# Chunked recurrence of layer 0: PSUM bank placement and issue order of the state products (y, query-state, h) in the tensor engine's group loop, with the matching ScalarE and VectorE reads

A Trainium2 kernel in raw Bass, reviewed for correctness before it was run.

## The reference

~~~python
import numpy as np
import jax
import jax.numpy as jnp
def _softmax(x, axis=-1):
    return jax.nn.softmax(x, axis=axis)
def _gelu(x):
    return jax.nn.gelu(x, approximate=True)
def _silu(x):
    return jax.nn.silu(x)
def _sigmoid(x):
    return jax.nn.sigmoid(x)
def _layernorm(x, axis=-1, eps=1e-05):
    m = jnp.mean(x, axis=axis, keepdims=True)
    v = jnp.var(x, axis=axis, keepdims=True)
    return (x - m) / jnp.sqrt(v + eps)
def _scatter_add(tgt, idx, src, axis=0):
    return tgt.at[idx].add(src)
def _segment_sum(src, seg, n):
    return jax.ops.segment_sum(src, seg, n)
kernel_name = 'mk_prb_d2_jaxref_r8_79cd21'
def setup_inputs(seed: int=0):
    np.random.seed(seed)
    _w = jnp.asarray
    def _L0_attn_setup():
        import jax, jax.numpy as jnp
        import numpy as np
        B, L, D, H, DK, DV = (2, 128, 128, 16, 64, 64)
        EPS = 1e-05
        def _silu(x):
            return x * jax.nn.sigmoid(x)
        key = jax.random.key(seed)
        ks = jax.random.split(key, 16)
        w = lambda k, shp: jax.random.normal(k, shp, dtype=jnp.float32) * 0.02
        return {'hidden_states': jax.random.normal(ks[0], (B, L, D), jnp.float32), 'Wq': w(ks[1], (D, H * DK)), 'bq': jnp.zeros((H * DK,), jnp.float32), 'Wk': w(ks[2], (D, H * DK)), 'bk': jnp.zeros((H * DK,), jnp.float32), 'Wv': w(ks[3], (D, H * DV)), 'bv': jnp.zeros((H * DV,), jnp.float32), 'Wb': w(ks[4], (D, H)), 'bb': jnp.zeros((H,), jnp.float32), 'Wfd': w(ks[5], (D, H)), 'bfd': jnp.zeros((H,), jnp.float32), 'fast_decay_bias': jnp.full((H,), -1.0, jnp.float32), 'Wsd': w(ks[6], (D, H)), 'bsd': jnp.zeros((H,), jnp.float32), 'slow_decay_bias': jnp.full((H,), 2.0, jnp.float32), 'Wfg': w(ks[7], (D, H)), 'bfg': jnp.zeros((H,), jnp.float32), 'Wsg': w(ks[8], (D, H)), 'bsg': jnp.zeros((H,), jnp.float32), 'Wg': w(ks[9], (D, H * DV)), 'bg': jnp.zeros((H * DV,), jnp.float32), 'onorm_w': jnp.ones((DV,), jnp.float32), 'Wo': w(ks[10], (H * DV, D)), 'bo': jnp.zeros((D,), jnp.float32), 'resonance_flux': jnp.float32(0.05)}
    _L0_attn_in = _L0_attn_setup()
    def _L0_ffn_setup():
        import jax, jax.numpy as jnp
        import numpy as np
        BLOCK = 16
        _GRID = jnp.array([0.0, 0.5, 1.0, 1.5, 2.0, 3.0, 4.0, 6.0], dtype=jnp.float32)
        _MID = jnp.array([0.25, 0.75, 1.25, 1.75, 2.5, 3.5, 5.0], dtype=jnp.float32)
        def fp4_quant_dequant(x):
            shape = x.shape
            xb = x.reshape(shape[:-1] + (shape[-1] // BLOCK, BLOCK))
            scale = jnp.max(jnp.abs(xb), axis=-1, keepdims=True) / 6.0
            scale = jnp.maximum(scale, jnp.float32(1e-12))
            xn = xb / scale
            idx = jnp.searchsorted(_MID, jnp.abs(xn))
            q = _GRID[idx] * jnp.sign(xn) * scale
            return q.reshape(shape)
        def fp4_linear(x, w):
            xq = fp4_quant_dequant(x)
            wq = fp4_quant_dequant(w)
            return jnp.einsum('bsk,nk->bsn', xq, wq)
        key = jax.random.key(seed)
        k1, k2, k3, k4 = jax.random.split(key, 4)
        H, I = (128, 352)
        x = jax.random.normal(k1, (4, 512, H), dtype=jnp.float32)
        w_gate = jax.random.normal(k2, (I, H), dtype=jnp.float32) * 0.02
        w_up = jax.random.normal(k3, (I, H), dtype=jnp.float32) * 0.02
        w_down = jax.random.normal(k4, (H, I), dtype=jnp.float32) * 0.02
        return {'x': x, 'w_gate': w_gate, 'w_up': w_up, 'w_down': w_down}
    _L0_ffn_in = _L0_ffn_setup()
    def _L1_attn_setup():
        import jax, jax.numpy as jnp
        import numpy as np
        DIM = 128
        H = 16
        D = DIM // H
        SCALE = D ** (-0.5)
        key = jax.random.key(seed)
        ks = jax.random.split(key, 7)
        B, N = (2, 256)
        x = jax.random.normal(ks[0], (B, N, DIM), dtype=jnp.float32)
        y = jax.random.normal(ks[1], (B, N, DIM), dtype=jnp.float32)
        s = DIM ** (-0.5)
        Wq = jax.random.normal(ks[2], (DIM, DIM), dtype=jnp.float32) * s
        Wk = jax.random.normal(ks[3], (DIM, DIM), dtype=jnp.float32) * s
        Wv = jax.random.normal(ks[4], (DIM, DIM), dtype=jnp.float32) * s
        Wp = jax.random.normal(ks[5], (DIM, DIM), dtype=jnp.float32) * s
        bp = jnp.zeros((DIM,), dtype=jnp.float32)
        return {'x': x, 'y': y, 'Wq': Wq, 'Wk': Wk, 'Wv': Wv, 'Wp': Wp, 'bp': bp}
    _L1_attn_in = _L1_attn_setup()
    def _L1_ffn_setup():
        import jax, jax.numpy as jnp
        import numpy as np
        D_MODEL = 128
        D_HIDDEN = 512
        NUM_EXPERTS = 8
        B, T = (2, 256)
        key = jax.random.key(seed)
        ks = jax.random.split(key, 8)
        s = 0.02
        x = jax.random.normal(ks[0], (B, T, D_MODEL), dtype=jnp.float32)
        Wg = jax.random.normal(ks[1], (D_MODEL, NUM_EXPERTS), dtype=jnp.float32) * s
        bg = jnp.zeros((NUM_EXPERTS,), dtype=jnp.float32)
        W1 = jax.random.normal(ks[2], (NUM_EXPERTS, D_MODEL, D_HIDDEN), dtype=jnp.float32) * s
        b1 = jnp.zeros((NUM_EXPERTS, D_HIDDEN), dtype=jnp.float32)
        W2 = jax.random.normal(ks[3], (NUM_EXPERTS, D_HIDDEN, D_MODEL), dtype=jnp.float32) * s
        b2 = jnp.zeros((NUM_EXPERTS, D_MODEL), dtype=jnp.float32)
        return {'x': x, 'Wg': Wg, 'bg': bg, 'W1': W1, 'b1': b1, 'W2': W2, 'b2': b2}
    _L1_ffn_in = _L1_ffn_setup()
    _d = {'L0_attn_hidden_states': _L0_attn_in['hidden_states'], 'L0_attn_Wq': _L0_attn_in['Wq'], 'L0_attn_bq': _L0_attn_in['bq'], 'L0_attn_Wk': _L0_attn_in['Wk'], 'L0_attn_bk': _L0_attn_in['bk'], 'L0_attn_Wv': _L0_attn_in['Wv'], 'L0_attn_bv': _L0_attn_in['bv'], 'L0_attn_Wb': _L0_attn_in['Wb'], 'L0_attn_bb': _L0_attn_in['bb'], 'L0_attn_Wfd': _L0_attn_in['Wfd'], 'L0_attn_bfd': _L0_attn_in['bfd'], 'L0_attn_fast_decay_bias': _L0_attn_in['fast_decay_bias'], 'L0_attn_Wsd': _L0_attn_in['Wsd'], 'L0_attn_bsd': _L0_attn_in['bsd'], 'L0_attn_slow_decay_bias': _L0_attn_in['slow_decay_bias'], 'L0_attn_Wfg': _L0_attn_in['Wfg'], 'L0_attn_bfg': _L0_attn_in['bfg'], 'L0_attn_Wsg': _L0_attn_in['Wsg'], 'L0_attn_bsg': _L0_attn_in['bsg'], 'L0_attn_Wg': _L0_attn_in['Wg'], 'L0_attn_bg': _L0_attn_in['bg'], 'L0_attn_onorm_w': _L0_attn_in['onorm_w'], 'L0_attn_Wo': _L0_attn_in['Wo'], 'L0_attn_bo': _L0_attn_in['bo'], 'L0_attn_resonance_flux': _L0_attn_in['resonance_flux'], 'L0_ffn_w_gate': _L0_ffn_in['w_gate'], 'L0_ffn_w_up': _L0_ffn_in['w_up'], 'L0_ffn_w_down': _L0_ffn_in['w_down'], 'L1_attn_y': _L1_attn_in['y'], 'L1_attn_Wq': _L1_attn_in['Wq'], 'L1_attn_Wk': _L1_attn_in['Wk'], 'L1_attn_Wv': _L1_attn_in['Wv'], 'L1_attn_Wp': _L1_attn_in['Wp'], 'L1_attn_bp': _L1_attn_in['bp'], 'L1_ffn_Wg': _L1_ffn_in['Wg'], 'L1_ffn_bg': _L1_ffn_in['bg'], 'L1_ffn_W1': _L1_ffn_in['W1'], 'L1_ffn_b1': _L1_ffn_in['b1'], 'L1_ffn_W2': _L1_ffn_in['W2'], 'L1_ffn_b2': _L1_ffn_in['b2']}
    _x0 = _d['L0_attn_hidden_states']
    _d['L0_attn_hidden_states'] = jax.random.normal(jax.random.fold_in(jax.random.key(seed), 1), (4, 1024, 128), dtype=_x0.dtype)
    del _x0
    return _d
def reference(L0_attn_hidden_states, L0_attn_Wq, L0_attn_bq, L0_attn_Wk, L0_attn_bk, L0_attn_Wv, L0_attn_bv, L0_attn_Wb, L0_attn_bb, L0_attn_Wfd, L0_attn_bfd, L0_attn_fast_decay_bias, L0_attn_Wsd, L0_attn_bsd, L0_attn_slow_decay_bias, L0_attn_Wfg, L0_attn_bfg, L0_attn_Wsg, L0_attn_bsg, L0_attn_Wg, L0_attn_bg, L0_attn_onorm_w, L0_attn_Wo, L0_attn_bo, L0_attn_resonance_flux, L0_ffn_w_gate, L0_ffn_w_up, L0_ffn_w_down, L1_attn_y, L1_attn_Wq, L1_attn_Wk, L1_attn_Wv, L1_attn_Wp, L1_attn_bp, L1_ffn_Wg, L1_ffn_bg, L1_ffn_W1, L1_ffn_b1, L1_ffn_W2, L1_ffn_b2):
    def _L0_attn_ref(hidden_states, Wq, bq, Wk, bk, Wv, bv, Wb, bb, Wfd, bfd, fast_decay_bias, Wsd, bsd, slow_decay_bias, Wfg, bfg, Wsg, bsg, Wg, bg, onorm_w, Wo, bo, resonance_flux):
        import jax, jax.numpy as jnp
        import numpy as np
        B, L, D, H, DK, DV = (2, 128, 128, 16, 64, 64)
        EPS = 1e-05
        def _silu(x):
            return x * jax.nn.sigmoid(x)
        Bn, Ln, Dn = hidden_states.shape
        hs = hidden_states
        q = _silu(hs @ Wq + bq).reshape(Bn, Ln, H, DK).transpose(0, 2, 1, 3)
        k = _silu(hs @ Wk + bk).reshape(Bn, Ln, H, DK).transpose(0, 2, 1, 3)
        v = _silu(hs @ Wv + bv).reshape(Bn, Ln, H, DV).transpose(0, 2, 1, 3)
        beta = jax.nn.sigmoid(hs @ Wb + bb).transpose(0, 2, 1)
        fd = jax.nn.sigmoid(hs @ Wfd + bfd + fast_decay_bias).transpose(0, 2, 1)
        sd = jax.nn.sigmoid(hs @ Wsd + bsd + slow_decay_bias).transpose(0, 2, 1)
        fg = jax.nn.sigmoid(hs @ Wfg + bfg).transpose(0, 2, 1)
        sg = jax.nn.sigmoid(hs @ Wsg + bsg).transpose(0, 2, 1)
        q = q * jax.lax.rsqrt(jnp.sum(q * q, axis=-1, keepdims=True) + 1e-06)
        k = k * jax.lax.rsqrt(jnp.sum(k * k, axis=-1, keepdims=True) + 1e-06)
        xs = (q.transpose(2, 0, 1, 3), k.transpose(2, 0, 1, 3), v.transpose(2, 0, 1, 3), beta.transpose(2, 0, 1), fd.transpose(2, 0, 1), sd.transpose(2, 0, 1), fg.transpose(2, 0, 1), sg.transpose(2, 0, 1))
        S0 = jnp.zeros((Bn, H, DK, DV), hs.dtype)
        rf = resonance_flux
        def _cap(S):
            n = jnp.sqrt(jnp.sum(S * S, axis=(-2, -1), keepdims=True))
            return S / jnp.maximum(1.0, n / float(DK))
        def step(carry, x):
            S_f, S_s = carry
            qt, kt, vt, bt, fdt, sdt, fgt, sgt = x
            S_f = fdt[..., None, None] * S_f
            S_s = sdt[..., None, None] * S_s
            err_f = vt - jnp.einsum('bhk,bhkv->bhv', kt, S_f)
            err_s = vt - jnp.einsum('bhk,bhkv->bhv', kt, S_s)
            bkt = bt[..., None, None] * kt[..., :, None]
            S_f = S_f + bkt * err_f[..., None, :]
            S_s = S_s + bkt * err_s[..., None, :]
            S_fc = _cap(S_f + rf * S_s)
            S_sc = _cap(S_s + rf * S_f)
            ot = fgt[..., None] * jnp.einsum('bhk,bhkv->bhv', qt, S_fc) + sgt[..., None] * jnp.einsum('bhk,bhkv->bhv', qt, S_sc)
            return ((S_fc, S_sc), ot)
        _, o = jax.lax.scan(step, (S0, S0), xs)
        o = o.transpose(1, 0, 2, 3)
        g = (hs @ Wg + bg).reshape(Bn, Ln, H, DV)
        o = o * jax.lax.rsqrt(jnp.mean(o * o, axis=-1, keepdims=True) + EPS)
        o = o * onorm_w * _silu(g)
        o = o.reshape(Bn, Ln, H * DV) @ Wo + bo
        return o
    def _L0_ffn_ref(x, w_gate, w_up, w_down):
        import jax, jax.numpy as jnp
        import numpy as np
        BLOCK = 16
        _GRID = jnp.array([0.0, 0.5, 1.0, 1.5, 2.0, 3.0, 4.0, 6.0], dtype=jnp.float32)
        _MID = jnp.array([0.25, 0.75, 1.25, 1.75, 2.5, 3.5, 5.0], dtype=jnp.float32)
        def fp4_quant_dequant(x):
            shape = x.shape
            xb = x.reshape(shape[:-1] + (shape[-1] // BLOCK, BLOCK))
            scale = jnp.max(jnp.abs(xb), axis=-1, keepdims=True) / 6.0
            scale = jnp.maximum(scale, jnp.float32(1e-12))
            xn = xb / scale
            idx = jnp.searchsorted(_MID, jnp.abs(xn))
            q = _GRID[idx] * jnp.sign(xn) * scale
            return q.reshape(shape)
        def fp4_linear(x, w):
            xq = fp4_quant_dequant(x)
            wq = fp4_quant_dequant(w)
            return jnp.einsum('bsk,nk->bsn', xq, wq)
        gate = fp4_linear(x, w_gate)
        y = fp4_linear(x, w_up)
        h = jax.nn.silu(gate) * y
        return fp4_linear(h, w_down)
    def _L1_attn_ref(x, y, Wq, Wk, Wv, Wp, bp):
        import jax, jax.numpy as jnp
        import numpy as np
        DIM = 128
        H = 16
        D = DIM // H
        SCALE = D ** (-0.5)
        B, N, C = x.shape
        q = (x @ Wq.T).reshape(B, N, H, D)
        k = (x @ Wk.T).reshape(B, N, H, D)
        v = (x @ Wv.T).reshape(B, N, H, D)
        attn = jnp.einsum('bnhd,blhd->bhnl', q, k)
        causal = jnp.triu(jnp.ones((N, N), dtype=bool), k=1)
        attn = jnp.where(causal[None, None], -jnp.inf, attn)
        attn = jax.nn.softmax(SCALE * attn, axis=-1)
        out = jnp.einsum('bhnl,blhd->bnhd', attn, v).reshape(B, N, C)
        return out @ Wp.T + bp
    def _L1_ffn_ref(x, Wg, bg, W1, b1, W2, b2):
        import jax, jax.numpy as jnp
        import numpy as np
        D_MODEL = 128
        D_HIDDEN = 512
        NUM_EXPERTS = 8
        B, T = (2, 256)
        gate_logits = jnp.einsum('btd,de->bte', x, Wg) + bg
        gate_scores = jax.nn.softmax(gate_logits, axis=-1)
        top1_idx = jnp.argmax(gate_scores, axis=-1)
        top1_mask = jax.nn.one_hot(top1_idx, NUM_EXPERTS, dtype=x.dtype)
        top1_weight = jnp.sum(gate_scores * top1_mask, axis=-1, keepdims=True)
        h = jax.nn.silu(jnp.einsum('btd,edh->bteh', x, W1) + b1)
        o = jnp.einsum('bteh,ehd->bted', h, W2) + b2
        y = jnp.sum(o * top1_mask[..., None], axis=2) * top1_weight
        return y
    x = L0_attn_hidden_states
    xn = _layernorm(x, axis=-1)
    x = x + _L0_attn_ref(xn, L0_attn_Wq, L0_attn_bq, L0_attn_Wk, L0_attn_bk, L0_attn_Wv, L0_attn_bv, L0_attn_Wb, L0_attn_bb, L0_attn_Wfd, L0_attn_bfd, L0_attn_fast_decay_bias, L0_attn_Wsd, L0_attn_bsd, L0_attn_slow_decay_bias, L0_attn_Wfg, L0_attn_bfg, L0_attn_Wsg, L0_attn_bsg, L0_attn_Wg, L0_attn_bg, L0_attn_onorm_w, L0_attn_Wo, L0_attn_bo, L0_attn_resonance_flux) + _L0_ffn_ref(xn, L0_ffn_w_gate, L0_ffn_w_up, L0_ffn_w_down)
    xn = _layernorm(x, axis=-1)
    x = x + _L1_attn_ref(xn, L1_attn_y, L1_attn_Wq, L1_attn_Wk, L1_attn_Wv, L1_attn_Wp, L1_attn_bp) + _L1_ffn_ref(xn, L1_ffn_Wg, L1_ffn_bg, L1_ffn_W1, L1_ffn_b1, L1_ffn_W2, L1_ffn_b2)
    return x
_drawn_inputs = setup_inputs
def setup_inputs(seed=0):
    import zlib
    import numpy as np
    out = dict(_drawn_inputs(seed))
    spreads = {'L0_attn_bq': (0.0, 0.1),
     'L0_attn_bk': (0.0, 0.1),
     'L0_attn_bv': (0.0, 0.1),
     'L0_attn_bb': (0.0, 2.0),
     'L0_attn_bfd': (0.0, 2.0),
     'L0_attn_fast_decay_bias': (-1.0, 0.6),
     'L0_attn_bsd': (0.0, 2.0),
     'L0_attn_slow_decay_bias': (2.0, 0.6),
     'L0_attn_bfg': (0.0, 2.0),
     'L0_attn_bsg': (0.0, 2.0),
     'L0_attn_bg': (0.0, 0.1),
     'L0_attn_onorm_w': (1.0, 0.6),
     'L0_attn_bo': (0.0, 0.1),
     'L1_attn_bp': (0.0, 0.1),
     'L1_ffn_bg': (0.0, 0.577),
     'L1_ffn_b1': (0.0, 0.8),
     'L1_ffn_b2': (0.0, 0.445)}
    factors = {'L0_attn_Wb': 8.0,
     'L0_attn_Wfd': 8.0,
     'L0_attn_Wsd': 8.0,
     'L0_attn_Wfg': 22.309,
     'L0_attn_Wsg': 22.272,
     'L0_ffn_w_gate': 5.521,
     'L0_ffn_w_up': 5.348,
     'L0_ffn_w_down': 5.38,
     'L1_ffn_Wg': 2.951,
     'L1_ffn_W1': 6.217,
     'L1_ffn_W2': 5.652}
    for name, (base, spread) in spreads.items():
        noise = np.random.default_rng([zlib.crc32(name.encode()), seed]).standard_normal(out[name].shape)
        drawn = base * np.exp(spread * noise) if base else spread * noise
        out[name] = jnp.asarray(drawn.astype(out[name].dtype))
    for name, factor in factors.items():
        out[name] = (out[name] * factor).astype(out[name].dtype)
    return out
~~~

## The kernel before

This version passed the check below.

Parts that the change does not touch are left out, as marked.

~~~python
from contextlib import ExitStack
import concourse.bass as bass
import numpy as np
from concourse import mybir
F32 = mybir.dt.float32
BF16 = mybir.dt.bfloat16
ALU = mybir.AluOpType
ACT = mybir.ActivationFunctionType
AX = mybir.AxisListType.X
ds = bass.ds
P = 128
D = 128
B, L = 4, 1024
T = B * L // P
H0, DK = 16, 64
HD = H0 * DK
INNER = 352
BLOCK = 16
H1, D1 = 16, 8
E1, HID = 8, 512
LN_EPS = 1e-5
TB = L // P
STEPS = 4
MASKED = -1e30
BOUND = 0.99 * DK
SUB = 16
NB = P // SUB
LEVELS = 3
# ... lines 29 to 41 left out
def layer_kernel(nc, a, out):
    ctx = ExitStack()
    with ctx:
        def sem(name):
            return ctx.enter_context(nc.semaphore(name))
        def sb(name, shape, dt=F32, scope=ctx):
            return scope.enter_context(nc.sbuf_tensor(name, shape, dt))
        def dram(name, shape):
            return nc.dram_tensor(name, shape, F32, kind="Internal").ap()
# ... lines 51 to 62 left out
        banks = ctx.enter_context(nc.psum_tensor("banks", [P, 8 * 512], F32))
# ... lines 64 to 79 left out
        NW = 6 * P + INNER
# ... lines 81 to 143 left out
        cf = sb("cf", [P, 64], scope=sT)
        kqt = sb("kqt", [P, 8, 2, P], scope=sT)
        cv = sb("cv", [P, 2, H0, DK], scope=sT)
        S_t = sb("S_t", [P, 8, 2 * DK], scope=sT)
        ss_sb = sb("ss_sb", [P, 2, 4, P], scope=sT)
        st_sb = sb("st_sb", [P, 2, 4, P], scope=sT)
        gt_sb = sb("gt_sb", [P, 2, 4, P], scope=sT)
        xs = sb("xs", [P, 2, 4, P], scope=sT)
        tw = sb("tw", [P, 2, 4, P], scope=sT)
        ttw = sb("ttw", [P, 2, 4, P], scope=sT)
        a_sb = sb("a_sb", [P, 2, 4, P], scope=sT)
        ag = sb("ag", [P, 2, 4, P], scope=sT)
        h_sb = sb("h_sb", [P, 2, 4, DK], scope=sT)
        ny = sb("ny", [P, 2, 4, P], scope=sT)
        zs = sb("zs", [P, 2, 2, P], scope=sT)
        za = sb("za", [P, 2, 2, 2, 2, DK], scope=sT)
# ... lines 160 to 179 left out
        S = sb("S", [P, DK, DK], scope=s3)
# ... lines 181 to 210 left out
        SLOT = 9
# ... lines 212 to 242 left out
        TRI = TB * (TB + 1) // 2 * P
# ... lines 244 to 365 left out
        y_mm = sem("y_mm")
        ny_set = sem("ny_set")
        am_mm = sem("am_mm")
        a_kept = sem("a_kept")
        hm_mm = sem("hm_mm")
        h_kept = sem("h_kept")
        z_mm = sem("z_mm")
        qs_mm = sem("qs_mm")
# ... lines 374 to 397 left out
        max_split = sem("max_split")
        again = [gu_in, p_std, ka_turned, kt_kept, ss_mm, ss_kept, pb_set, pb_out, pball_in, gate_set, gate_out, cc_set, nb_in, inv_set, inv_out, pc_in, zero_set, lm_set, kq_turned, kq_kept, sq_set, nrm_mm, nrm_set, nrm_out, cf_kept, cv_set, kq_mm, g_mm2, ss_set, st_set, g_kept, y_mm, ny_set, am_mm, a_kept, hm_mm, h_kept, z_mm]
        (ld5, mask_set, c_set, x1_staged, x1_turned, x1T_set, v_mm, v_set, w_staged, pj_mm, qk_set, a_mm, mx_read, mx_turned, qaug_set, b_mm, exp_done, c_mm, v_on, o_norm, ld6, o_staged, o1_turned, o1T_set, pr_mm, pr_added, r_exp, r_ready1, r_staged, r_turned, rT_set, rb_mm, rb_added, h_mm, h_silu, e_mm, e_added, out_stored) = again
        block = ctx.enter_context(nc.Block())
# ... lines 402 to 420 left out
        def ffn_steps(eng, step):
            step(0, True)
            step(1, True)
            with eng.Fori(1, T // 2 - 1) as j:
                for y in range(2):
                    step(2 * j + y, True, y)
            step(T - 2, False)
            step(T - 1, False)
        def buffer_a(u):
            return u % 2 if u < 16 else 1
# ... lines 431 to 523 left out
        def chunk_pool(pool):
# ... lines 525 to 563 left out
            with pool.Fori(0, B) as b:
                with pool.Fori(0, TB) as c:
                    i = b * TB + c
                    for g in range(4):
# ... lines 568 to 570 left out
                        pool.wait_ge(g_kept, at)
                        pool.tensor_tensor(ag[:, y, :, :], a_sb[:, y, :, :], gt_sb[:, y, :, :], ALU.mult).then_inc(ag_set, 1)
                    pool.wait_ge(o_set, 4 * i + 4)
                    pool.dma_start(ms[ds(i, 1), :, :].rearrange("a p n -> (a p) n"), o_sb[:, :]).then_inc(o_kept, 16)
            end_phase(pool)
            end_phase(pool)
        def chunk_pe(pe):
# ... lines 578 to 595 left out
            pe.wait_ge(lm_set, 5 + 3 * LEVELS)
            def heads(g):
                return [(m, 4 * g + m, slice(64 * (m % 2), 64 * (m % 2) + 64), (4 * g + m) // 2) for m in range(4)]
            def cols(bk, m, w=P):
                return bk[:, w * m:w * m + w]
            with pe.Fori(0, B) as b:
                with pe.Fori(0, TB // 2) as c:
                    for n in range(2):
                        i = b * TB + c * 2 + n
                        k_ = qkv_t[:, n, HD:2 * HD]
                        v_ = qkv_t[:, n, 2 * HD:3 * HD]
                        pe.wait_ge(tile_in[n], 16 * 14 * (b * (TB // 2) + c + 1))
                        pe.wait_ge(o_set, 4 * i)
                        pe.wait_ge(s_new, 4 * i)
                        for w, at in ((1, 0), (0, 2)):
                            for p in range(8):
                                last = pe.transpose(cols(bank[at + p // 4], p % 4), qkv_t[:, n, w * HD + P * p:w * HD + P * p + P], ident[:, :])
                        pe.transpose(bank[4][:, 0:64], cft[:, n, :], ident[0:64, 0:64]).then_inc(kq_turned, 1)
                        pe.wait_ge(sq_set, i + 1)
# ... lines 615 to 618 left out
                        for q in range(2):
# ... lines 620 to 622 left out
                            for g in pair:
                                bk = bank[4 * (g % 2):4 * (g % 2) + 4]
                                if g >= 2:
                                    pe.wait_ge(o_set, at(g) - 2)
                                    pe.wait_ge(s_new, at(g) - 2)
                                for m, h, r, p in heads(g):
                                    last = pe.matmul(bk[m % 2][:, 256 * (m // 2):256 * (m // 2) + 256], kqt[r, p, 0, :],
                                                     kqt[r, p, :, :].rearrange("p w t -> p (w t)"), start=True, stop=True)
                                last.then_inc(kq_mm, 1)
                                for m, h, r, p in heads(g):
                                    last = pe.matmul(cols(bk[2 + m % 2], m // 2), rt_[32 * (m % 2):32 * (m % 2) + 16, n, p, :], lt_[32 * (m % 2):32 * (m % 2) + 16, n, p, :],
                                                     start=True, stop=True)
                                last.then_inc(g_mm2, 1)
                            for lv in range(LEVELS):
                                def cur(buf, kind, g, h):
                                    return blk[:, n, kind, h, :] if lv == 0 else buf[:, g % 2, h % 4, :]
                                for g in pair:
                                    bk = bank[4 * (g % 2):4 * (g % 2) + 4]
                                    if lv == 0:
                                        pe.wait_ge(ss_set, at(g))
                                        pe.wait_ge(g_kept, at(g))
                                    else:
                                        pe.wait_ge(tw_set[lv - 1], at(g))
                                    for m, h, r, p in heads(g):
                                        last = pe.matmul(cols(bk[3], m), ss_sb[:, g % 2, m, :], cur(tw, 0, g, h), start=True, stop=True)
                                    last.then_inc(x_mm[lv], 1)
                                for g in pair:
                                    bk = bank[4 * (g % 2):4 * (g % 2) + 4]
                                    pe.wait_ge(x_set[lv], at(g))
                                    if lv == 0:
                                        pe.wait_ge(st_set, at(g))
                                    else:
                                        pe.wait_ge(ttw_set[lv - 1], at(g))
                                    for m, h, r, p in heads(g):
                                        last = pe.matmul(cols(bk[0], m), cur(ttw, 1, g, h), xs[:, g % 2, m, :], start=True, stop=True)
                                    last.then_inc(u_mm[lv], 1)
                                    if lv < LEVELS - 1:
                                        for m, h, r, p in heads(g):
                                            last = pe.matmul(cols(bk[1], m), xs[:, g % 2, m, :], cur(ttw, 1, g, h), start=True, stop=True)
                                        last.then_inc(ut_mm[lv], 1)
                            for g in pair:
                                bk = bank[4 * (g % 2):4 * (g % 2) + 4]
                                for m, h, r, p in heads(g):
                                    last = pe.matmul(cols(bk[3 - m % 2], m // 2), kqt[r, p, 0, :], S_t[r, p, :], start=True, stop=True)
                                last.then_inc(y_mm, 1)
                            for g in pair:
                                bk = bank[4 * (g % 2):4 * (g % 2) + 4]
                                pe.wait_ge(tw_set[LEVELS - 1], at(g))
                                for m, h, r, p in heads(g):
                                    last = pe.matmul(cols(bk[1], m), tw[:, g % 2, m, :], st_sb[:, g % 2, m, :], start=True, stop=True)
                                last.then_inc(am_mm, 1)
                                pe.wait_ge(ny_set, at(g))
                                for m, h, r, p in heads(g):
                                    last = pe.matmul(cols(bk[2], m, 64), tw[:, g % 2, m, :], k_[:, DK * h:DK * h + DK], start=True, stop=True)
                                last.then_inc(hm_mm, 1)
                            for g in pair:
                                bk = bank[4 * (g % 2):4 * (g % 2) + 4]
                                pe.wait_ge(ny_set, at(g))
                                pe.wait_ge(h_kept, at(g))
                                pe.wait_ge(cv_set, i + 1)
                                for m, h, r, p in heads(g):
                                    pe.matmul(bk[0][r, P * (m // 2):P * (m // 2) + P], h_sb[:, g % 2, m, :], ny[:, g % 2, m, :], start=True, stop=True)
                                    last = pe.matmul(bk[0][r, 256 + P * (m // 2):256 + P * (m // 2) + P], h_sb[:, g % 2, m, :],
                                                     cv[:, :, h, :], start=True, stop=True)
                                last.then_inc(z_mm, 1)
                                pe.wait_ge(a_kept, at(g))
                                for m, h, r, p in heads(g):
                                    pe.matmul(cols(bk[2 + m % 2], m // 2), kqt[r, p, 1, :], S_t[r, p, :], start=True, stop=False)
                                    last = pe.matmul(cols(bk[2 + m % 2], m // 2), a_sb[:, g % 2, m, :], ny[:, g % 2, m, :], start=False, stop=True)
                                last.then_inc(qs_mm, 1)
                                pe.wait_ge(ag_set, at(g))
                                for m, h, r, p in heads(g):
                                    last = pe.matmul(cols(bk[1], m, 64), ag[:, g % 2, m, :], v_[:, DK * h:DK * h + DK], start=True, stop=True)
                                last.then_inc(av_mm, 1)
            end_phase(pe)
            pe.wait_ge(bmin_set, 1)
            pe.transpose(bank[0][0:1, 0:P], bmin[:, :], ident[:, :]).then_inc(bt_mm, 1)
            end_phase(pe)
        def chunk_act(act):
            with act.Fori(0, T // 2) as c:
                for n in range(2):
                    i = 2 * c + n
                    act.wait_ge(ka_turned, i + 1)
                    act.wait_ge(ss_mm, 4 * i)
                    for q in range(2):
                        act.copy(kta[:, 512 * q:512 * q + 512], bank[q]).then_inc(kt_kept, 1)
                    act.wait_ge(nblk_out[n], 16 * NB * c)
                    for g in range(4):
                        act.wait_ge(ss_mm, 4 * i + 2 * (g // 2) + 2)
                        h = 8 * (g // 2) + g % 2
                        act.copy(ssa[:, n, h:h + 7:2, :], bank[2 + g].rearrange("p (h t) -> p h t", t=P)).then_inc(ss_kept, 1)
            end_phase(act)
            end_phase(act)
            with act.Fori(0, B) as b:
                with act.Fori(0, TB) as c:
                    i = b * TB + c
                    act.wait_ge(kq_turned, i + 1)
                    for w, at in ((0, 0), (1, 2)):
                        for q in range(2):
                            act.copy(kqt[:, 4 * q:4 * q + 4, w, :], bank[at + q].rearrange("p (h t) -> p h t", t=P)).then_inc(kq_kept, 1)
                    act.wait_ge(nrm_mm, i + 1)
                    act.copy(nrm_sb[:, ds(i, 1), :].rearrange("p a j -> p (a j)"), bank[5][0:H0, 0:2]).then_inc(nrm_set, 1)
                    for q in range(2):
                        pair = (2 * q, 2 * q + 1)
                        for g in pair:
                            y = g % 2
                            act.wait_ge(kq_mm, 4 * i + g + 1)
                            act.copy(ss_sb[:, y, :, :].rearrange("p (k e) t -> p e k t", e=2),
                                     banks[:, 2048 * y:2048 * y + 1024].rearrange("p (e k w t) -> p e k w t", e=2, w=2, t=P)[:, :, :, 0, :])\
                                .then_inc(ss_set, 1)
                        for g in pair:
                            y = g % 2
                            act.wait_ge(y_mm, 4 * i + g + 1)
                            act.mul(ny[:, y, 0:4:2, :], bank[4 * y + 3][:, 0:256].rearrange("p (k t) -> p k t", t=P), -1.0)
                            act.mul(ny[:, y, 1:4:2, :], bank[4 * y + 2][:, 0:256].rearrange("p (k t) -> p k t", t=P), -1.0).then_inc(ny_set, 1)
                        for g in pair:
                            y = g % 2
                            act.wait_ge(am_mm, 4 * i + g + 1)
                            act.copy(a_sb[:, y, :, :].rearrange("p h t -> p (h t)"), bank[4 * y + 1]).then_inc(a_kept, 1)
                            act.wait_ge(hm_mm, 4 * i + g + 1)
                            act.copy(h_sb[:, y, :, :].rearrange("p h t -> p (h t)"), bank[4 * y + 2][:, 0:256]).then_inc(h_kept, 1)
            end_phase(act)
            act.wait_ge(bd_in, 16 * 5 * H0)
            act.activation(bnx[:, :, :], bn0[:, :, :], ACT.Sqrt).then_inc(bn_root, 1)
            act.activation(rf_abs[:, :], rf_c[:, :], ACT.Abs).then_inc(bn_root, 1)
            end_phase(act)
        def chunk_dve(dve, seq):
            dve.wait_ge(gu_in, 16 * (4 * H0 + 1))
            dve.wait_ge(cc_set, 1)
            seq.link(dve.tensor_scalar(one_rf[:, :], rf_c[:, :], 1.0, None, ALU.add))
            seq.link(dve.tensor_reduce(bmask[:, :], ident[:, :].rearrange("p (h j) -> p j h", j=NB), AX, ALU.add))
            seq.link(dve.memset(cc[:, 0, 0, :, SUB:SUB + 1], 1.0))
            seq.link(dve.memset(cc[:, 0, 1, :, SUB + 1:SUB + 2], 1.0))
            full = [P, T, SUB + 2]
            for t in range(SUB):
                src, dst = cc[:, t % 2], cc[:, (t + 1) % 2]
                fd_, sd_, fg_, sg_ = (gu[:, k, :, t].unsqueeze(2).to_broadcast(full) for k in range(4))
                seq.link(dve.tensor_tensor(ca[:, 0], src[:, 0], fd_, ALU.mult))
                seq.link(dve.tensor_tensor(ca[:, 1], src[:, 1], sd_, ALU.mult))
                seq.link(dve.scalar_tensor_tensor(out=dst[:, 0], in0=ca[:, 1], scalar=rf_c[:, 0:1], in1=ca[:, 0], op0=ALU.mult, op1=ALU.add))
                seq.link(dve.scalar_tensor_tensor(out=dst[:, 1], in0=ca[:, 0], scalar=rf_c[:, 0:1], in1=ca[:, 1], op0=ALU.mult, op1=ALU.add))
                seq.link(dve.tensor_copy(dst[:, :, :, t], one_rf[:, 0:1].unsqueeze(2).to_broadcast([P, 2, T])))
                seq.link(dve.tensor_tensor(ca[:, 0], dst[:, 0], fg_, ALU.mult))
                seq.link(dve.tensor_tensor(ca[:, 1], dst[:, 1], sg_, ALU.mult))
                seq.link(dve.tensor_tensor(gl[:, :, :, t], ca[:, 0], ca[:, 1], ALU.add))
            last = cc[:, SUB % 2]
            for m in range(2):
                seq.link(dve.tensor_copy(pb[:, :, 2 * m:2 * m + 2], last[:, m, :, SUB:SUB + 2]))
            dve.tensor_copy(bmask[:, 0:1], bmask[:, 0:1]).then_inc(pb_set, 1)
            dve.wait_ge(pb_set, 1)
            dve.wait_ge(pball_in, 16 * H0)
            pv = pball[:, :].rearrange("p (j t q) -> p j t q", j=NB, q=4)
            wide = [P, T, SUB]
            seq.link(dve.memset(rb[:, 0:2, :, :], 0.0))
            for j in range(NB):
                for m in range(2):
                    out_ = rb[:, 2 * (j + 1) + m, :, :] if j < NB - 1 else cend[:, m]
                    r_ = last[:, m, :, 0:SUB]
                    if j == 0:
                        seq.link(dve.tensor_scalar(out_, r_, bmask[:, 0:1], None, ALU.mult))
                        continue
# ... lines 784 to 832 left out
            with dve.Fori(0, B) as b:
                dve.wait_ge(s_new, b * (4 * TB))
                dve.memset(S_t[:, :, :], 0.0).then_inc(s_zero, 1)
                with dve.Fori(0, TB // 2) as c:
                    ch.start(b * (TB // 2) + c)
                    for n in range(2):
# ... lines 839 to 841 left out
                        dve.wait_ge(s_new, 4 * i)
                        ch.link(dve.tensor_tensor(sqs[:, :], S_t[:, :, :].rearrange("p h v -> p (h v)"), S_t[:, :, :].rearrange("p h v -> p (h v)"), ALU.mult))
                        dve.tensor_reduce(sqr[:, :], sqs[:, :].rearrange("p (q v) -> p q v", v=DK), AX, ALU.add).then_inc(sq_set, 1)
                        dve.wait_ge(kq_turned, i + 1)
# ... lines 846 to 850 left out
                        for q in range(2):
# ... lines 852 to 864 left out
                                dve.wait_ge(g_mm2, at(g))
                                dve.tensor_tensor(gt_sb[:, y, :, :].rearrange("p (k e) t -> p e k t", e=2),
                                                  banks[:, 2048 * y + 1024:2048 * y + 2048].rearrange("p (e c) -> p e c", e=2)[:, :, 0:256]
                                                  .rearrange("p e (k t) -> p e k t", t=P),
                                                  blk[:, n, 2, 4 * g:4 * g + 4, :].rearrange("p (k e) t -> p e k t", e=2), ALU.add).then_inc(g_kept, 1)
                            for lv in range(LEVELS):
                                for g in pair:
                                    y = g % 2
                                    dve.wait_ge(x_mm[lv], at(g))
                                    dve.tensor_tensor(xs[:, y, :, :], ps4(4 * y + 3), lmask[:, lv, :].unsqueeze(1).to_broadcast([P, 4, P]), ALU.mult)\
                                        .then_inc(x_set[lv], 1)
                                for g in pair:
                                    y = g % 2
                                    old = blk[:, n, 0, 4 * g:4 * g + 4, :] if lv == 0 else tw[:, y, :, :]
                                    oldT = blk[:, n, 1, 4 * g:4 * g + 4, :] if lv == 0 else ttw[:, y, :, :]
                                    dve.wait_ge(u_mm[lv], at(g))
                                    dve.tensor_tensor(tw[:, y, :, :], old, ps4(4 * y), ALU.subtract).then_inc(tw_set[lv], 1)
                                    if lv < LEVELS - 1:
                                        dve.wait_ge(ut_mm[lv], at(g))
                                        dve.tensor_tensor(ttw[:, y, :, :], oldT, ps4(4 * y + 1), ALU.subtract).then_inc(ttw_set[lv], 1)
                            for g in pair:
                                y = g % 2
                                dve.wait_ge(z_mm, at(g))
                                st = S_t[:, 2 * g:2 * g + 2, :]
                                zz = bank[4 * y][:, 0:256].rearrange("p (q v) -> p q v", q=2)
                                ww = bank[4 * y][:, 256:512].rearrange("p (q m v) -> p q m v", q=2, m=2)
                                ch.link(dve.tensor_tensor(zs[:, y, :, :], st, zz, ALU.add))
                                sh = [P, 2, 2, DK]
                                pcv = pcb[:, :].rearrange("p (t h m k) -> p t h m k", t=T, h=8, m=2)[:, ds(i, 1), 2 * g:2 * g + 2, :, :]\
                                    .rearrange("p a h m k -> p (a h) m k")
                                zv = zs[:, y, :, :].rearrange("p q (k v) -> p q k v", k=2)
                                for k in range(2):
                                    ch.link(dve.tensor_tensor(za[:, y, k], zv[:, :, k:k + 1, :].to_broadcast(sh), pcv[:, :, :, k:k + 1].to_broadcast(sh), ALU.mult))
                                ch.link(dve.tensor_tensor(za[:, y, 0], za[:, y, 0], za[:, y, 1], ALU.add))
                                dve.wait_ge(qs_mm, at(g))
                                dve.tensor_tensor(st.rearrange("p q (m v) -> p q m v", m=2), za[:, y, 0], ww, ALU.add).then_inc(s_new, 1)
                                ov = o_sb[:, 256 * g:256 * g + 256].rearrange("p (h v) -> p h v", v=DK)
                                if g == 0:
                                    dve.wait_ge(o_kept, 16 * i)
                                for e in range(2):
                                    oq = bank[4 * y + 2 + e][:, 0:256].rearrange("p (h m v) -> p h m v", m=2, v=DK)
                                    gm_ = cf[:, 0:32].rearrange("p (m h) -> p h m", m=2)[:, 4 * g + e:4 * g + 4:2, :].unsqueeze(3).to_broadcast([P, 2, 2, DK])
                                    ch.link(dve.tensor_tensor(oa[:, y, e:4:2, :, :], oq, gm_, ALU.mult))
                                dve.wait_ge(av_mm, at(g))
                                ch.link(dve.tensor_tensor(ov, oa[:, y, :, 0, :], oa[:, y, :, 1, :], ALU.add))
                                dve.tensor_tensor(ov, ov, bank[4 * y + 1][:, 0:256].rearrange("p (h v) -> p h v", v=DK), ALU.add).then_inc(o_set, 1)
                            if q == 1:
                                dve.wait_ge(o_set, at(3))
                                dve.wait_ge(s_new, at(3))
                                dve.sem_inc(tile_free[n], 1)
                    ch.end()
            end_phase(dve)
            dve.wait_ge(bd_in, 16 * 5 * H0)
            dve.wait_ge(bn_root, 2)
            bdv = bd[:, 0:2, :, :]
            for t in range(P):
                sh = [P, 2, B]
                cur_ = bnx[:, :, :].rearrange("p b j -> p j b") if t == 0 else bh[:, (t - 1), :, :]
                seq.link(dve.tensor_tensor(bt[:, :, :], cur_, bdv[:, :, :, t], ALU.mult))
                seq.link(dve.tensor_tensor(bt[:, :, :], bt[:, :, :], bd[:, 2, :, t].unsqueeze(1).to_broadcast(sh), ALU.add))
                for j in range(2):
                    last = dve.scalar_tensor_tensor(out=bh[:, t, j, :], in0=bt[:, 1 - j, :], scalar=rf_abs[:, 0:1], in1=bt[:, j, :], op0=ALU.mult, op1=ALU.add)
                    seq.done(last)
                dve.wait_ge(v_seq, seq.base + seq.n)
            seq.link(dve.tensor_scalar(bh[:, :, :, :], bh[:, :, :, :], BOUND, None, ALU.is_le))
            dve.tensor_reduce(bmin[:, :], bh[:, :, :, :].rearrange("p t j b -> p (t j b)"), AX, ALU.min).then_inc(bmin_set, 1)
            dve.wait_ge(bt_mm, 1)
            seq.link(dve.tensor_reduce(bmin[0:1, :], bank[0][0:1, 0:P], AX, ALU.min))
            seq.link(dve.tensor_scalar(bmin[0:1, :], bmin[0:1, :], -1.0, 1.0, ALU.mult, ALU.add))
            dve.tensor_copy(capped_flag[:, :], bmin[0:1, :]).then_inc(flag_set, 1)
            end_phase(dve)
        def capped(eng):
            eng.wait_ge(flag_set, 1)
            flag = eng.value_load(capped_flag[0:1, 0:1], min_val=0, max_val=1)
            return eng.If(flag > 0)
        @block.sync
        def _(sp):
            xv = a["x"].rearrange("(t p) d -> p t d", p=P)
            for c in range(4):
                sp.dma_start(res[:, 8 * c:8 * c + 8, :], xv[:, 8 * c:8 * c + 8, :]).then_inc(ld, 16)
            sp.wait_ge(const_set, 1)
# ... lines 946 to 1093 left out
        def _(pe):
# ... lines 1095 to 1145 left out
            with pe.Fori(0, T // 2) as j:
                for y in range(2):
                    i = 2 * j + y
                    pe.wait_ge(p_staged, i + 1)
                    for n in range(8):
                        pe.wait_ge(p_silu, 8 * i + n + 1)
                        pe.matmul(bank[n], st_p[:, y, :], wproj[:, 512 * n:512 * n + 512], start=True, stop=False)
                        pe.matmul(bank[n], ones3[:, :], bias3[:, 512 * n:512 * n + 512], start=False, stop=True).then_inc(p_mm, 1)
            pe.wait_ge(p_silu, 8 * T + 8)
            pe.wait_ge(vv_set, T)
# ... lines 1156 to 1176 left out
            with pe.Fori(0, T) as i:
# ... lines 1178 to 1183 left out
                for c in range(8):
                    pe.matmul(bank[2][:, 0:D], ogT[:, c, :], wout[:, c, :], start=(c == 0), stop=False)
                pe.matmul(bank[2][:, 0:D], ones_row[:, :], bout[:, :], start=False, stop=True).then_inc(o_mm, 1)
            end_phase(pe)
            pe.wait_ge(cleared, len(again))
# ... lines 1189 to 1200 left out
            with pe.Fori(0, B) as b:
                with pe.Fori(0, 4) as r:
# ... lines 1203 to 1222 left out
                    def for_maxima(u):
# ... lines 1224 to 1235 left out
                        pe.matmul(bank[at + t // 4][:, P * (t % 4):P * (t % 4) + P], ident_b[:, :], above[:, :],
                                  start=False, stop=True).then_inc(a_mm, 1)
                    def for_weights(u):
                        g, j, at = u // TB, u % TB, 2 * buffer_b(u)
# ... lines 1240 to 1249 left out
                        for n in range((wide + 511) // 512):
# ... lines 1251 to 1253 left out
                            if n == 0:
                                last = pe.matmul(bank[at][:, 0:P], ident_b[:, :], below[:, :], start=False, stop=True)
                        last.then_inc(b_mm, 1)
                    def values(g, t):
# ... lines 1258 to 1291 left out
            with pe.Fori(0, T) as i:
# ... lines 1293 to 1296 left out
                pe.wait_ge(pr_added, i)
                pe.matmul(bank[1][:, 0:D], oT1[:, :], wp1[:, :], start=True, stop=False)
                pe.matmul(bank[1][:, 0:D], ones_row[:, :], bp1[:, :], start=False, stop=True).then_inc(pr_mm, 1)
            pe.wait_ge(pr_added, T)
            with pe.Fori(0, T // 4) as i:
# ... lines 1302 to 1327 left out
        def _(act):
# ... lines 1329 to 1335 left out
            for m in range(2):
                act.copy(wguT[:, m, :], bank[m][:, 0:3 * P]).then_inc(wT_done, 1)
            act.copy(wdT[:, 0:2, :], bank[2][:, 0:2 * P].rearrange("p (c d) -> p c d", c=2))
            act.copy(wdT[0:INNER - 2 * P, 2, :], bank[2][0:INNER - 2 * P, 2 * P:3 * P]).then_inc(wT_done, 1)
            def begin_tile(i, y):
                act.wait_ge(x_turned, i + 1)
                act.copy(xnT[:, ds(i * P, P)], bank[0][:, 0:P]).then_inc(xT_done, 1)
                act.wait_ge(gu_done, i)
                act.copy(xqT[:, :], bank[0][:, P:2 * P]).then_inc(xT_done, 1)
                act.wait_ge(gu_done, i + 1)
                if not (isinstance(i, int) and i < 2):
# ... lines 1347 to 1354 left out
            def ffn_act(i, more, y=None):
# ... lines 1356 to 1359 left out
                act.wait_ge(down_done, i)
                act.copy(hqT[:, 0:2, :], bank[5][:, 0:2 * P].rearrange("p (c d) -> p c d", c=2)).then_inc(hT_done, 1)
                act.copy(hqT[0:INNER - 2 * P, 2, :], bank[5][0:INNER - 2 * P, 2 * P:3 * P]).then_inc(hT_done, 1)
                if more:
                    signs(i + 2, y)
# ... lines 1365 to 1401 left out
            with act.Fori(0, T) as i:
# ... lines 1403 to 1405 left out
                for n in range(2):
                    act.copy(ogT[:, 4 * n:4 * n + 4, :].rearrange("p c d -> p (c d)"), bank[n]).then_inc(ogT_set, 1)
            end_phase(act)
            act.wait_ge(cleared, len(again))
# ... lines 1410 to 1414 left out
            with act.Fori(0, T) as i:
                act.wait_ge(x1_turned, i + 1)
                act.copy(xnT1[:, ds(i * P, P)], bank[0][:, 0:P]).then_inc(x1T_set, 1)
                act.wait_ge(v_mm, i)
                act.copy(xt_x[:, :], bank[0][:, 0:P]).then_inc(x1T_set, 1)
            act.wait_ge(r_ready1, 1)
            act.activation(rt[:, 1, :, :], rt[:, 0, :, :], ACT.Exp).then_inc(r_exp, 1)
            with act.Fori(0, B) as b:
                with act.Fori(0, 4) as r:
                    i = b * 4 + r
                    for z in range(4):
# ... lines 1426 to 1429 left out
                        if z % 2:
                            act.activation(hi[:, 1, :], source, ACT.Identity, bias=part[:, 4:5]).then_inc(hi_set, 1)
                            for w in (z - 1, z):
                                act.wait_ge(rest_set, 4 * i + w + 1)
                                if w >= 2:
                                    act.wait_ge(qk_set, 4 * i + w - 1)
                                act.copy(mid[:, w % 2, :], rest[:, w % 2, :]).then_inc(mid_set, 1)
                        else:
                            act.copy(hi[:, 0, :], source).then_inc(hi_set, 1)
                    for u in range(32):
                        g, j = u // TB, u % TB
# ... lines 1441 to 1447 left out
            with act.Fori(0, T) as i:
                act.wait_ge(o1_turned, i + 1)
                act.wait_ge(pr_mm, i)
                act.copy(oT1[:, :], bank[0][:, 0:P]).then_inc(o1T_set, 1)
            act.wait_ge(ld6, 16 * 13)
            with act.Fori(0, T // 4) as i:
                act.wait_ge(r_turned, i + 1)
                act.copy(rT[:, :], bank[6][0:E1, :]).then_inc(rT_set, 1)
                for e in range(E1):
                    act.wait_ge(e_mm, i * E1 + max(e - 1, 0))
# ... lines 1458 to 1461 left out
        def _(dve):
# ... lines 1463 to 1549 left out
            with capped(dve):
# ... lines 1551 to 1558 left out
                PER = 3 + 2 * STEPS * 9
                rec = Count(dve, v_rec, per=PER)
                with dve.Fori(0, L // (2 * STEPS)) as i:
# ... lines 1562 to 1564 left out
                    for s in range(2 * STEPS):
                        n, k = s // STEPS, s % STEPS
                        at = 2 * STEPS * i + s + 1
                        q_, k_, v_ = (qkv[:, n, w, k, :] for w in range(3))
                        if k == 0:
                            dve.wait_ge(qkv_in[n], 16 * 24 * (i + 1))
                            dve.wait_ge(o_stored[n], 64 * i)
                        if s:
                            dve.wait_ge(state_set, at - 1)
                        rec.link(dve.tensor_tensor(prod[:, :, :], S[:, :, :], k_.unsqueeze(2).to_broadcast([P, DK, DK]), ALU.mult))
                        rec.link(dve.tensor_reduce(small[:, 0, :], prod[:, :, :].rearrange("p k v -> p v k"), AX, ALU.add))
                        rec.link(dve.scalar_tensor_tensor(out=small[:, 1, :], in0=small[:, 0, :], scalar=gcur[:, 1, s:s + 1], in1=v_, op0=ALU.mult, op1=ALU.add))
                        rec.link(dve.tensor_tensor(outer[:, :, :], k_.unsqueeze(2).to_broadcast([P, DK, DK]),
                                                   small[:, 1, :].unsqueeze(1).to_broadcast([P, DK, DK]), ALU.mult))
                        dve.scalar_tensor_tensor(out=Snew[:, :], in0=S[:, :, :].rearrange("p k v -> p (k v)"), scalar=gcur[:, 0, s:s + 1],
# ... lines 1580 to 1725 left out
def kernel(**inputs):
# ... lines 1727 to 1734 left out
    for w in ("Wq", "Wk", "Wv", "Wg", "Wo"):
        arrays[w] = m[w]
    arrays["bproj"] = np.concatenate([m["bq"], m["bk"], m["bv"], m["bg"]])[None]
    arrays["bias_part"] = np.array([[0, 0], [-1, 0], [-1, -1]], np.float32)
    arrays["wgate"] = np.concatenate([m["Wb"], m["Wfd"], m["Wsd"], m["Wfg"], m["Wsg"]], 1)
# ... lines 1740 to 1768 left out
    arrays = {k: np.ascontiguousarray(v) for k, v in arrays.items()}
    nc = bacc.Bacc("TRN2", target_bir_lowering=False, num_devices=1)
    a = {k: nc.dram_tensor("in_" + k, v.shape, F32, kind="ExternalInput").ap() for k, v in arrays.items()}
    out = nc.dram_tensor("out_0", (B * L, D), F32, kind="ExternalOutput").ap()
# ... lines 1773 to 1776 left out
~~~

## The change

The change shortens the tensor engine's critical path in each pair of head groups. The query-times-state products are issued right after the key-times-state products, into the unused upper halves of the same two banks, and the later `a_sb` by `ny` product accumulates onto them. The `h` product moves to `bk[0]`, which is free once the last `tw` is formed, so it no longer waits for ScalarE to negate `y`. Start flags are given only to the first matmul in each bank, so that the later column ranges overwrite and then accumulate.

~~~diff
--- before.py
+++ after.py
@@ -662,19 +662,20 @@
                                         last.then_inc(ut_mm[lv], 1)
                             for g in pair:
                                 bk = bank[4 * (g % 2):4 * (g % 2) + 4]
                                 for m, h, r, p in heads(g):
-                                    last = pe.matmul(cols(bk[3 - m % 2], m // 2), kqt[r, p, 0, :], S_t[r, p, :], start=True, stop=True)
+                                    last = pe.matmul(cols(bk[3 - m % 2], m // 2), kqt[r, p, 0, :], S_t[r, p, :], start=(m < 2), stop=True, skip_group_check=True)
                                 last.then_inc(y_mm, 1)
+                                for m, h, r, p in heads(g):
+                                    pe.matmul(cols(bk[3 - m % 2], 2 + m // 2), kqt[r, p, 1, :], S_t[r, p, :], start=False, stop=False, skip_group_check=True)
                             for g in pair:
                                 bk = bank[4 * (g % 2):4 * (g % 2) + 4]
                                 pe.wait_ge(tw_set[LEVELS - 1], at(g))
                                 for m, h, r, p in heads(g):
                                     last = pe.matmul(cols(bk[1], m), tw[:, g % 2, m, :], st_sb[:, g % 2, m, :], start=True, stop=True)
                                 last.then_inc(am_mm, 1)
-                                pe.wait_ge(ny_set, at(g))
                                 for m, h, r, p in heads(g):
-                                    last = pe.matmul(cols(bk[2], m, 64), tw[:, g % 2, m, :], k_[:, DK * h:DK * h + DK], start=True, stop=True)
+                                    last = pe.matmul(cols(bk[0], m, 64), tw[:, g % 2, m, :], k_[:, DK * h:DK * h + DK], start=True, stop=True)
                                 last.then_inc(hm_mm, 1)
                             for g in pair:
                                 bk = bank[4 * (g % 2):4 * (g % 2) + 4]
                                 pe.wait_ge(ny_set, at(g))
@@ -686,10 +687,9 @@
                                                      cv[:, :, h, :], start=True, stop=True)
                                 last.then_inc(z_mm, 1)
                                 pe.wait_ge(a_kept, at(g))
                                 for m, h, r, p in heads(g):
-                                    pe.matmul(cols(bk[2 + m % 2], m // 2), kqt[r, p, 1, :], S_t[r, p, :], start=True, stop=False)
-                                    last = pe.matmul(cols(bk[2 + m % 2], m // 2), a_sb[:, g % 2, m, :], ny[:, g % 2, m, :], start=False, stop=True)
+                                    last = pe.matmul(cols(bk[3 - m % 2], 2 + m // 2), a_sb[:, g % 2, m, :], ny[:, g % 2, m, :], start=False, stop=True, skip_group_check=True)
                                 last.then_inc(qs_mm, 1)
                                 pe.wait_ge(ag_set, at(g))
                                 for m, h, r, p in heads(g):
                                     last = pe.matmul(cols(bk[1], m, 64), ag[:, g % 2, m, :], v_[:, DK * h:DK * h + DK], start=True, stop=True)
@@ -739,9 +739,9 @@
                             y = g % 2
                             act.wait_ge(am_mm, 4 * i + g + 1)
                             act.copy(a_sb[:, y, :, :].rearrange("p h t -> p (h t)"), bank[4 * y + 1]).then_inc(a_kept, 1)
                             act.wait_ge(hm_mm, 4 * i + g + 1)
-                            act.copy(h_sb[:, y, :, :].rearrange("p h t -> p (h t)"), bank[4 * y + 2][:, 0:256]).then_inc(h_kept, 1)
+                            act.copy(h_sb[:, y, :, :].rearrange("p h t -> p (h t)"), bank[4 * y][:, 0:256]).then_inc(h_kept, 1)
             end_phase(act)
             act.wait_ge(bd_in, 16 * 5 * H0)
             act.activation(bnx[:, :, :], bn0[:, :, :], ACT.Sqrt).then_inc(bn_root, 1)
             act.activation(rf_abs[:, :], rf_c[:, :], ACT.Abs).then_inc(bn_root, 1)
@@ -901,9 +901,9 @@
                                 ov = o_sb[:, 256 * g:256 * g + 256].rearrange("p (h v) -> p h v", v=DK)
                                 if g == 0:
                                     dve.wait_ge(o_kept, 16 * i)
                                 for e in range(2):
-                                    oq = bank[4 * y + 2 + e][:, 0:256].rearrange("p (h m v) -> p h m v", m=2, v=DK)
+                                    oq = bank[4 * y + 3 - e][:, 256:512].rearrange("p (h m v) -> p h m v", m=2, v=DK)
                                     gm_ = cf[:, 0:32].rearrange("p (m h) -> p h m", m=2)[:, 4 * g + e:4 * g + 4:2, :].unsqueeze(3).to_broadcast([P, 2, 2, DK])
                                     ch.link(dve.tensor_tensor(oa[:, y, e:4:2, :, :], oq, gm_, ALU.mult))
                                 dve.wait_ge(av_mm, at(g))
                                 ch.link(dve.tensor_tensor(ov, oa[:, y, :, 0, :], oa[:, y, :, 1, :], ALU.add))
~~~

## The check

The check is the build for the chip, then a run in the instruction-level simulator with its race detector on. The run must end, and the outputs must be finite and agree with the reference within bounds. The ways it can end:

A. it passes
B. a data race: two accesses to the same memory (SBUF, PSUM or DRAM) that nothing orders, a PSUM bank conflict among them
C. a semaphore race: a wait that different increments can meet, or an increment or clear that is not ordered with a wait and can change what the wait sees
D. deadlock or hang: instructions wait on each other for ever, whether the build finds the cycle, the simulator stops, or the run times out
E. NaN or inf turns up in an output or on the way
F. wrong values: finite, but they differ from the reference by more than the check allows
G. a read of memory that was never written or still holds another tile's data, or an access out of bounds
H. the build refuses the kernel: no space, an operand or instruction that the hardware rules do not allow, or a check of the builder such as low-precision accumulation
I. the chip stops the program with an error

## The review, before the run

**Banks per group.** With y = g % 2, `bk` is `bank[4y..4y+3]`. The two groups of a pair never share a bank, so each group can be traced alone.

**`bk[0]`, new home of h.** The last earlier reader is VectorE's `tw` subtraction from `ps4(4 * y)`. `pe.wait_ge(tw_set[LEVELS - 1], at(g))` stands before both am and hm. ScalarE's copy of `bank[4 * y][:, 0:256]` waits for `hm_mm`, and the z matmuls wait for `h_kept`. VectorE's `zz` and `ww` reads end before `s_new`, which the next pair waits for. Safe.

**`bk[1]`.** am, then ScalarE's copy, then av behind `a_kept` and `ag_set`. Unchanged and safe.

**Written-bits in `bk[2]` and `bk[3]`.** y of m=0 starts `bk[3]` and y of m=1 starts `bk[2]`. Each clears the whole bank. m=2 and m=3 then overwrite columns 128:256 on clear bits. The early query products overwrite 256:512 and set the bits. No later start touches these banks before `a_sb`·`ny` adds with `start=False`, because am, hm, z and av use banks 0 and 1. The sums are right.

**Row tiles.** Even m uses partitions 0:64 and `bk[3]`. Odd m uses 64:128 and `bk[2]`. The query products keep that mapping, so two row tiles do not meet in a bank.

**Readback.** `bank[4 * y + 3 - e][:, 256:512]` matches `cols(bk[3 - m % 2], 2 + m // 2)` with e = m % 2, and the (h, m, v) split is unchanged.

**Operands.** `S_t` is rewritten only after `qs_mm`, which still follows the early read in tensor-engine order. `kqt[..., 1, :]` is loaded before the group starts.

**Counts and deadlock.** Each of `y_mm`, `ny_set`, `am_mm`, `hm_mm`, `h_kept` and `qs_mm` still rises once per group. Dropping one `ny_set` wait leaves the one before z. ScalarE does ny for both groups, then a and h for each. The tensor engine needs nothing from it out of that order, so there is no cycle.

**Least trusted place: `bk[2]` and `bk[3]` just after `y_mm`.** The increment sits on the last y matmul:

`last.then_inc(y_mm, 1)`

Directly after it, with no wait, come four more matmuls:

`pe.matmul(cols(bk[3 - m % 2], 2 + m // 2), kqt[r, p, 1, :], ..., start=False, stop=False, ...)`

ScalarE is released by that same increment. It runs `act.mul(ny[:, y, 0:4:2, :], bank[4 * y + 3][:, 0:256]...)` and then the same on `bank[4 * y + 2][:, 0:256]`.

The tensor engine is therefore writing columns 256:512 of both banks, on all 128 partitions, while ScalarE reads columns 0:256 of them. The first order between the two is `pe.wait_ge(ny_set, at(g))` before z, which comes after the early products. The columns are disjoint, but the Trainium skill's PSUM page says a collision is judged per bank and 32-partition quadrant, and that disjoint columns of one bank still collide.

The overlap is not marginal. For g=0 ScalarE has finished the `ss_sb` copies and is waiting on `y_mm`. It starts as soon as y lands, just as four 128-column fp32 matmuls are issued.

The previous version had no such overlap here. Between `y_mm` and `ny_set` the tensor engine wrote only the other group's banks and `bk[1]`, and the first write back into `bk[2]` stood behind `pe.wait_ge(ny_set, at(g))`. The visible code elsewhere also parts engines by bank. For example, the norm output goes to `bank[5]` while `bank[4]` holds the transposed `cft`.

Moving the `y_mm` increment to the last query product would order the two.

**Remaining doubt.** The detector might compare bytes only, in which case this version would pass. `skip_group_check=True` is a builder option whose handling is not visible here.

Chances: A 14%, B 77%, C 1%, D 1%, E 1%, F 2%, G 1%, H 2%, I 1%.

Forecast: B

## The result

The version failed with a data race.

~~~text
PsumBankConflict: PSUM bank conflict (core 0): Activation READ(banks) and the earlier PE WRITE(banks) both use PSUM bank 3, partitions 0-31, and nothing orders them: the earlier instruction is PE instruction #1786 and engine Activation is only synchronized with PE instructions through #1783. Two engines may not access one 2048-byte PSUM bank within the same 32-partition quadrant at the same time, reads included and whether or not their bytes overlap (here partitions 0-127 on PE and 0-127 on Activation): the bank is one single-ported RAM per partition and the hardware does not arbitrate. On trn2 the NEFF runs to completion and NRT reports TRAINIUM_NC_ERROR_TYPE_PSUM_COLLISION (NRT_EXEC_COMPLETED_WITH_ERR, code 1004), a colliding read can return corrupted data and a colliding Activation or DVE write is mostly dropped; measured for every pairing of a PE write, an Activation read or write and a DVE read or write in one block, clean across quadrants and across banks. Order the two with a semaphore wait, or put them on different banks. (neuron-cc's scheduler fences such pairs, in a pass concourse does not run; Tile serializes the accesses to each PSUM bank.)
Prior Instruction I-1925 :  PE Matmult out=[dt.float32@banks_set+1920:[[4096, 128], [1, 128]]] in=[dt.float32@S_t_set+128:[[1024, 64], [1, 128]], dt.float32@kqt_set+384:[[2048, 64], [1, 128]]] start_tensor_calc=False stop_tensor_calc=False tile_size=(64, 128) tile_position=(0, 0) 
Current Instruction I-4188 : ACT Activation wait:S[y_mm]>=R[Activation_tmp_4179] out=[dt.float32@ny_set:[[1024, 128], [256, 2], [1, 128]]] in=[dt.float32@banks_set+1536:[[4096, 128], [1, 256]], 0, -1, 0] func=ActivationFunctionType.Identity 
~~~

## The repair

A later version passed the same check. Against the failing version:

~~~diff
--- before.py
+++ after.py
@@ -657,22 +657,22 @@
                                         last = pe.matmul(cols(bk[0], m), cur(ttw, 1, g, h), xs[:, g % 2, m, :], start=True, stop=True)
                                     last.then_inc(u_mm[lv], 1)
                                     if lv < LEVELS - 1:
                                         for m, h, r, p in heads(g):
                                             last = pe.matmul(cols(bk[1], m), xs[:, g % 2, m, :], cur(ttw, 1, g, h), start=True, stop=True)
                                         last.then_inc(ut_mm[lv], 1)
                             for g in pair:
                                 bk = bank[4 * (g % 2):4 * (g % 2) + 4]
                                 for m, h, r, p in heads(g):
-                                    last = pe.matmul(cols(bk[3 - m % 2], m // 2), kqt[r, p, 0, :], S_t[r, p, :], start=(m < 2), stop=True, skip_group_check=True)
+                                    pe.matmul(cols(bk[3 - m % 2], m // 2), kqt[r, p, 0, :], S_t[r, p, :], start=(m < 2), stop=True, skip_group_check=True)
+                                for m, h, r, p in heads(g):
+                                    last = pe.matmul(cols(bk[3 - m % 2], 2 + m // 2), kqt[r, p, 1, :], S_t[r, p, :], start=False, stop=False, skip_group_check=True)
                                 last.then_inc(y_mm, 1)
-                                for m, h, r, p in heads(g):
-                                    pe.matmul(cols(bk[3 - m % 2], 2 + m // 2), kqt[r, p, 1, :], S_t[r, p, :], start=False, stop=False, skip_group_check=True)
                             for g in pair:
                                 bk = bank[4 * (g % 2):4 * (g % 2) + 4]
                                 pe.wait_ge(tw_set[LEVELS - 1], at(g))
                                 for m, h, r, p in heads(g):
                                     last = pe.matmul(cols(bk[1], m), tw[:, g % 2, m, :], st_sb[:, g % 2, m, :], start=True, stop=True)
                                 last.then_inc(am_mm, 1)
                                 for m, h, r, p in heads(g):
                                     last = pe.matmul(cols(bk[0], m, 64), tw[:, g % 2, m, :], k_[:, DK * h:DK * h + DK], start=True, stop=True)
                                 last.then_inc(hm_mm, 1)
~~~

## Why

**The fault.** In the changed group loop the tensor engine finishes the key-times-state products and signals ScalarE:

`last.then_inc(y_mm, 1)`

It then issues, with no wait, four more matmuls into the upper halves of the same two banks:

`pe.matmul(cols(bk[3 - m % 2], 2 + m // 2), kqt[r, p, 1, :], S_t[r, p, :], start=False, stop=False, skip_group_check=True)`

ScalarE's last wait is `act.wait_ge(y_mm, 4 * i + g + 1)` before it reads `bank[4 * y + 3][:, 0:256]` and then `bank[4 * y + 2][:, 0:256]`. Nothing orders those reads after the four later writes.

**Reading the message.** A bank is 512 fp32 columns.

- The PE output starts at `banks_set+1920` = 3·512 + 384, so it is bank 3, column 384. That is `cols(..., 2 + m // 2)` with m // 2 = 1. Even m goes to `bk[3]`, so m = 2.
- The operand offset `S_t_set+128` is p = 1. `kqt_set+384` = 1·256 + 128 is p = 1 in the query half. With p = (4g + m) // 2 and m = 2, g = 0, so y = 0.
- The Activation input starts at `banks_set+1536`, which is bank 3 from column 0, 256 columns wide, with scale -1. It is the first `act.mul` into `ny`, waiting on `S[y_mm]`.

The columns are disjoint: 384 to 511 on PE and 0 to 255 on Activation. The message says that bytes do not matter and that the same bank and quadrant do.

ScalarE is synchronized with PE through #1783 and the clashing write is #1786. If #1783 is the last y matmul and each matmul counts once, #1784 to #1786 are the query products m = 0, 1 and 2, which agrees with the offsets. The m = 0 write to bank 3 is just as unordered. So are m = 1 and m = 3 against the second `act.mul` on bank 2. The message names only one pair.

**The repair.** The y loop loses its increment. The query products move in front of it and supply `last`, so `last.then_inc(y_mm, 1)` now sits on the last query product. Matmuls complete in program order, so ScalarE's existing wait covers all eight writes. On the other side, the next tensor-engine writes to `bk[2]` and `bk[3]` are the `a_sb` by `ny` products, which stand behind `pe.wait_ge(ny_set, at(g))`. Both sides are thus ordered. This is a cure, not a silenced check: `y_mm` still rises once per group and the repair turns off no check that was on before it. The price is that ScalarE starts on `ny` four matmuls later.

Every change in the repair diff belongs to this move. The start flags, the column ranges, `skip_group_check=True`, the move of h to `bk[0]` and the dropped `ny_set` wait before h are the same in the failing and the passing version, so they were not enough by themselves to cause the failure.

**Not settled.** The runs do not show what the later start costs in time, or what values the failing version would have given.

## On a chip

Yes, harm is to be expected on a chip. The Trainium skill's PSUM page reports that a TensorE write against a ScalarE read in one bank and quadrant raises a collision error even at disjoint columns, and that colliding reads mostly return wrong data, so `ny` could be corrupted. No chip run of this kernel is shown; a given execution escapes if the two engines' accesses to each bank happen not to overlap, for instance if ScalarE begins after the four matmuls have drained.

## The review in hindsight

The review was right, and its forecast letter matches the result. The deciding step was to ask what the tensor engine issues between the `y_mm` increment and the first wait that ScalarE's read must precede, and then to compare by bank and quadrant: "The tensor engine is therefore writing columns 256:512 of both banks, on all 128 partitions, while ScalarE reads columns 0:256 of them." The message names bank 3 and the partition ranges on both sides, and its offsets give group 0, which the review had used as its example.

Comparing with the earlier version also helped. There, the tensor engine wrote only the other group's banks and `bk[1]` before its `ny_set` wait, which showed that the hazard was new.

The proposed fix, moving the increment to the last query product, is what the later version did. The clearance of the start flags and written-bits also held up, since the repaired version keeps them and passes. No real flaw stands out.

## What to carry to other kernels

When matmuls are added into the unused columns of a PSUM bank, check them against every reader of that bank and not only against readers of the same columns. On trn2 the unit of conflict is the bank by 32-partition quadrant, reads included.

A semaphore increment covers only what was issued up to the instruction that carries it. When work is moved earlier on an engine, look at what now follows the increment, and check that no write to any bank that the waiter will read is issued after it without a wait for that read.
